# A change to a kernel

A Trainium2 kernel in raw Bass. Each change is traced through the code before it is run; then its result is given, and at the end why.

## The inputs

The reference program's inputs, by name, type and shape:

~~~text
L0_attn_x: float32 [32, 256, 128]
L0_attn_wq: float32 [128, 1024]
L0_attn_wk_down: float32 [128, 64]
L0_attn_wv_down: float32 [128, 64]
L0_attn_wk_up: float32 [32, 128]
L0_attn_wv_up: float32 [32, 128]
L0_attn_wo: float32 [1024, 128]
L0_ffn_switch_w: float32 [128, 8]
L0_ffn_switch_b: float32 [8]
L0_ffn_w1: float32 [8, 128, 512]
L0_ffn_b1: float32 [8, 512]
L0_ffn_w2: float32 [8, 512, 128]
L0_ffn_b2: float32 [8, 128]
L1_attn_w_qkv: float32 [384, 128]
L1_attn_w_out: float32 [128, 128]
L1_attn_b_out: float32 [128]
L1_ffn_w_gate: int32 [384, 128]
L1_ffn_w_up: int32 [384, 128]
L1_ffn_w_down: int32 [128, 384]
L2_attn_ln_gamma: float32 [128]
L2_attn_ln_beta: float32 [128]
L2_attn_W_in: float32 [128, 512]
L2_attn_b_in: float32 [512]
L2_attn_conv_w: float32 [256, 3]
L2_attn_conv_b: float32 [256]
L2_attn_W_delta: float32 [256, 256]
L2_attn_b_delta: float32 [256]
L2_attn_W_out: float32 [256, 128]
L2_attn_b_out: float32 [128]
L2_ffn_W1: float32 [8, 512, 128]
L2_ffn_b1: float32 [8, 512]
L2_ffn_W2: float32 [8, 128, 512]
L2_ffn_b2: float32 [8, 128]
L3_attn_w_in: float32 [256, 128]
L3_attn_b_in: float32 [256]
L3_attn_w_a: float32 [128, 1, 32]
L3_attn_b_a: float32 [128]
L3_attn_w_b: float32 [128, 1, 32]
L3_attn_b_b: float32 [128]
L3_attn_w_out: float32 [128, 256]
L3_attn_b_out: float32 [128]
L3_ffn_wqkv: float32 [2, 128, 1536]
L3_ffn_q_scale: float32 [2, 64]
L3_ffn_k_scale: float32 [2, 64]
L3_ffn_wo: float32 [2, 512, 128]
L3_ffn_ln_g: float32 [2, 128]
L3_ffn_ln_b: float32 [2, 128]
L3_ffn_w1: float32 [2, 128, 682]
L3_ffn_b1: float32 [2, 682]
L3_ffn_w2: float32 [2, 341, 128]
L3_ffn_b2: float32 [2, 128]
~~~

## The kernel

This version passes the check below. Parts that the changes do not touch are left out, as marked.

~~~python
import itertools
from contextlib import ExitStack
import numpy as np
import concourse.bass as bass
from concourse import mybir
F32 = mybir.dt.float32
I32 = mybir.dt.int32
U32 = mybir.dt.uint32
BF16 = mybir.dt.bfloat16
ALU = mybir.AluOpType
ACT = mybir.ActivationFunctionType
AX = mybir.AxisListType
P = 128
B, T = 32, 256
N = B * T
C = 512
ROUNDS = N // (2 * C)
PAIRS = B // 2
EPS = 1e-5
NEG = -3.0e38
PRIME = 64
# ... lines 22 to 31 left out
class Step:
    def __init__(self, sem, by):
        self.sem, self.by, self.base, self.per = sem, by, by * PRIME, 0
        self.inc = (sem, by)
    def at(self, i, n=0):
        first = self.base + (n + 1) * self.by
        return (self.sem, i * (self.per * self.by) + first)
class Stage:
    def __init__(self, rounds, early=(), **per):
        self.rounds, self.early, self.per = rounds, early, per
    def __enter__(self):
        for name, per in self.per.items():
            STEPS[name].per = per
            STEPS[name].base += (name in self.early) * per * STEPS[name].by
    def __exit__(self, *_):
        for name, per in self.per.items():
            STEPS[name].base += self.rounds * per * STEPS[name].by
            STEPS[name].per = 0
STEPS = {}
NUMBER = []
COMPUTE = [
    "mean", "centered", "squared", "variance", "deviation", "logged", "scaled", "normed", "copied",
    "projected", "freed_act", "freed_dve", "scores", "masked", "rowmax", "exps", "turned", "turned_sb",
    "mixed", "rowsum", "widened", "attended", "table", "sumsq", "rnorm", "straight", "crossed", "rotated", "unit",
    "up", "act_a", "act_b", "gated", "down", "silu", "weighed", "added", "prep", "prep_sb",
    "m1", "m2", "m3", "m4", "v1", "v2", "v3", "v4", "v5", "v6", "v7", "v8", "v9", "a1", "a2", "a3",
    "a4", "g1", "g2", "g3", "g4", "g5", "t_add", "first",
# ... lines 59 to 64 stand in the diff
def cols(i, u, width, parts=2):
    return bass.ds(i * (parts * width) + u * width, width)
def build(nc, a, out):
    ctx = ExitStack()
    with ctx:
        def keep(name, shape, dt=F32):
            return ctx.enter_context(nc.sbuf_tensor(name, shape, dt))
        STEPS.clear()
        NUMBER.clear()
        for n in COMPUTE:
            STEPS[n] = Step(ctx.enter_context(nc.semaphore(n)), 1)
        for n in MOVES:
            STEPS[n] = Step(ctx.enter_context(nc.semaphore(n)), 16)
        for n in POOL_MOVES:
            STEPS[n] = Step(ctx.enter_context(nc.semaphore(n)), 16)
            STEPS[n].base = 0
        m = {
            "x": keep("x_res", [P, N]),
            "xn": keep("xn", [P, N + T]),
            "s": keep("s_branch", [P, N]),
            "ident": keep("ident", [P, P]),
            "mean": keep("mean_matrix", [P, P]),
# ... lines 87 to 91 left out
        ps = ctx.enter_context(nc.psum_tensor("banks", [P, 8, C], F32))
        start(nc, m, a)
        first_layer(nc, ps, m, a)
        layer_norm(nc, ps, m, m["x"], m["xn"])
        linear_attention(nc, ps, m, a)
        integer_ffn(nc, ps, m, a)
        layer_norm(nc, ps, m, m["x"], m["xn"])
        layer_norm(nc, ps, m, m["xn"], m["s"], (a["L2_attn_ln_gamma"], a["L2_attn_ln_beta"]))
        scan_mixer(nc, ps, m, a)
        grouped_ffn(nc, ps, m, a)
        layer_norm(nc, ps, m, m["x"], m["xn"])
        conv_mixer(nc, ps, m, a)
        for layer in range(DEPTH):
            local_attention(nc, ps, m, a, layer)
            with nc.sbuf_tensor(f"h_norm{layer}", [P, N], F32) as h:
                layer_norm(nc, ps, m, m["xn"], h, (a["L3_ffn_ln_g"][layer], a["L3_ffn_ln_b"][layer]), shifted=True)
                gelu_ffn(nc, ps, m, a, layer, h)
        finish(nc, m, out)
def on_chip(nc, mem):
    NUMBER.append(len(NUMBER))
    return lambda name, *shape, dt=F32: mem.enter_context(nc.sbuf_tensor(f"{name}_{NUMBER[-1]}", list(shape), dt))
def bank(ps, n, *shape):
    size = int(np.prod(shape))
    v = ps[:, n, 0:size]
    if len(shape) == 1:
        return v
    names = "abc"[:len(shape)]
    return v.rearrange(f"p ({' '.join(names)}) -> p {' '.join(names)}", **dict(zip(names[1:], shape[1:])))
def start(nc, m, a):
    S = STEPS
    with nc.Block() as block:
# ... lines 123 to 127 left out
        def _(pool):
# ... lines 129 to 135 left out
            pool.wait_ge(S["g1"].sem, PRIME + 2)
            pool.affine_select(out=m["ident"][:], in_=m["ident"][:], compare_op=ALU.not_equal, fill=1.0,
                               base=0, pattern=[[-1, P]], channel_multiplier=1)
            for qb in range(2):
                pool.affine_select(out=m["causal"][:, qb, :], in_=m["causal"][:, qb, :], compare_op=ALU.is_ge,
                                   fill=NEG, base=qb * P, pattern=[[-1, T]], channel_multiplier=1)
                last = pool.affine_select(out=m["band"][:, qb, :], in_=m["band"][:, qb, :], compare_op=ALU.is_ge,
                                          fill=NEG, base=qb * P, pattern=[[-1, T]], channel_multiplier=1)
            last.then_inc(S["g1"].sem, 1)
            pool.wait_ge(S["g1"].sem, PRIME + 3)
# ... lines 146 to 151 left out
    S = STEPS
# ... lines 153 to 162 left out
    S = STEPS
    R = ROUNDS
    with ExitStack() as mem:
        gate = on_chip(nc, mem)("gate", P, 2, C)
        with Stage(R, silu=2, weighed=2, added=2), nc.Block() as block:
# ... lines 168 to 173 left out
                        act.wait_ge(S["first"].sem, PRIME)
# ... lines 175 to 185 left out
                        sp.wait_ge(S["first"].sem, PRIME)
# ... lines 187 to 189 left out
    S = STEPS
# ... lines 191 to 195 left out
def layer_norm(nc, ps, m, src, dst, affine=None, shifted=False):
    S, W = STEPS, 4
    R = N // (W * C)
    with ExitStack() as mem:
        buf = on_chip(nc, mem)
# ... lines 201 to 209 left out
        with Stage(R, mean=W, centered=W, squared=W, variance=W, logged=W, deviation=W, scaled=W, normed=W,
                   copied=W), nc.Block() as block:
# ... lines 212 to 214 left out
                    pool.memset(hs[:], 0.0).then_inc(S["first"].sem, 1)
                    pool.wait_ge(S["first"].sem, S["first"].base + 1)
# ... lines 217 to 275 left out
def shift_in(pool, dst, src, i, u, width, free, parts=2, first=None):
    S = STEPS
    seqs = width // T
    pool.wait_ge(*free)
    pool.wait_ge(S["first"].sem, PRIME)
    for b in range(seqs):
        at = (i * (parts * width) + u * width if first is None else first) + b * T
        pool.tensor_copy(dst[0:64, b, :], src[0:64, bass.ds(at, T)])
        last = pool.tensor_copy(dst[64:128, b, 1:T], src[64:128, bass.ds(at, T - 1)])
# ... lines 285 to 300 left out
        buf = on_chip(nc, mem)
# ... lines 302 to 330 left out
def first_norm(nc, ps, m, a, r, w, rows, sorted_x):
    S, R = STEPS, ROUNDS * 2
    with ExitStack() as mem:
        buf = on_chip(nc, mem)
        xc, sq, sd = buf("ln_xc", P, 4, C), buf("ln_sq", P, 4, C), buf("ln_sd", P, 2, C)
        both, sb, zeros = buf("ident_switch", P, P + EXPERTS), buf("switch_b", P, EXPERTS), buf("zero_rows", P, 8, P)
# ... lines 337 to 342 left out
        def tokens(c):
            return slice(c * C, (c + 1) * C)
        def tile_bank(c, k):
            return 4 + 2 * (c % 2) + k // 2, (k % 2) * (P + EXPERTS)
        with Stage(R, mean=1, centered=1, squared=1, variance=1, logged=1, deviation=1, normed=1, turned=1, turned_sb=1,
# ... lines 348 to 351 left out
                pool.memset(zeros[:], 0.0).then_inc(S["g5"].sem, 1)
# ... lines 353 to 356 left out
                sp.wait_ge(S["g5"].sem, S["g5"].base + 1)
# ... lines 358 to 361 left out
            def _(pe):
                pe.wait_ge(S["g5"].sem, S["g5"].base + 1)
                for c in range(R + 4):
# ... lines 365 to 373 left out
                    if c >= 4:
                        pe.wait_ge(*S["normed"].at(c, -4))
                        pe.wait_ge(*S["v1"].at(c, -6))
                        for k in range(4):
                            b, at = tile_bank(c, k)
                            first = (c - 4) * C + k * P
# ... lines 380 to 417 left out
                        dve.tensor_tensor(m["xn"][:, tokens(c - 2)], xc[:, (c - 2) % 4], sd[:, c % 2], ALU.mult)\
# ... lines 419 to 421 left out
        with Stage(1, prep=1, prep_sb=1), nc.Block() as block:
# ... lines 423 to 439 left out
                dve.tensor_scalar(w["wq"][:].rearrange("p c l -> p (c l)"), ps[:, 0, 0:2 * P], float(P) ** -0.5, None,
                                  ALU.mult)
                dve.tensor_copy(w["wv"][:], bank(ps, 1, 2, P)).then_inc(*S["prep_sb"].inc)
def latent_attention(nc, ps, m, w, first_pair, pairs, move, weights):
    S = STEPS
    W = 3 * P
    with ExitStack() as mem:
        buf = on_chip(nc, mem)
        wq, wk, wv, wvd, hide, one = (w[n] for n in ("wq", "wk", "wv", "wvd", "hide", "one"))
        xf = buf("xf", P, 2, T)
# ... lines 450 to 515 left out
        with Stage(pairs, **names), Stage(1, moved0=TOK), nc.Block() as block:
# ... lines 517 to 563 left out
                            pool.tensor_copy(xf[:, u], m["xn"][:, at:at + T]).then_inc(*S["copied"].inc)
# ... lines 565 to 571 left out
            def _(act):
                act.preload_act_table_set("exp_and_others")
                def exps(i, j):
# ... lines 575 to 579 left out
                    for e in range(2):
                        head = 4 * c + 2 * s + e
                        for qb in range(2):
                            span = slice(qb * P, P + qb * T)
                            last = act.activation(pr[:, j % 2, e, span], ps[:, 2 * s + e, span], ACT.Exp,
                                                  bias=nm[:, s, qb, e:e + 1], accum_out=sums[:, u, qb, head:head + 1])
# ... lines 586 to 608 left out
                                act.wait_ge(S["first"].sem, PRIME)
# ... lines 610 to 649 left out
    S = STEPS
    E = EXPERTS
    with ExitStack() as mem:
        buf = on_chip(nc, mem)
# ... lines 654 to 656 left out
        before, ones = buf("before", P, P), buf("ones", P, E * TOK)
# ... lines 658 to 664 left out
        with Stage(1, v1=25, a1=1, m1=1), nc.Block() as block:
# ... lines 666 to 673 left out
                pool.memset(ones[:], 1.0).then_inc(S["g5"].sem, 1)
                pool.wait_ge(S["g5"].sem, S["g5"].base + 1)
                pool.tensor_copy(nums[:], ints[:])
                pool.affine_select(out=before[:], in_=before[:], compare_op=ALU.is_ge, fill=0.0, base=-1,
                                   pattern=[[1, P]], channel_multiplier=-1).then_inc(S["g5"].sem, 1)
            @block.tensor
            def _(pe):
                pe.wait_ge(S["g5"].sem, S["g5"].base + 2)
# ... lines 682 to 691 left out
                dve.wait_ge(S["g5"].sem, S["g5"].base + 2)
# ... lines 693 to 751 left out
def expert_tiles(nc, ps, m, r, up_w, down_w, bias2, sorted_x, sorted_y):
    S = STEPS
    R, LAG = TILES // 8, 2
    with ExitStack() as mem:
        buf = on_chip(nc, mem)
# ... lines 757 to 759 left out
        with Stage(R, made, turned=2, copied=2, up=8, gated=8, act_a=8, down=8, added=8, g1=8, g2=8, fetched0=1,
# ... lines 761 to 768 left out
                        sp.wait_ge(S["first"].sem, PRIME)
                        sp.dma_start(tile_rows(sorted_y, i * 8 + 4 * u, 4), ys[:, u]).then_inc(*S[f"stored{u}"].inc)
                        sp.wait_ge(*S["turned"].at(i, u - 1))
                        sp.wait_ge(S["first"].sem, PRIME)
# ... lines 773 to 785 left out
            def _(pe):
                pass_over(pe, "turned", 0, 1)
                turn(pe, -1, 1)
                with pe.Fori(0, R) as i:
                    for n in range(8 + LAG):
                        if n < 8:
                            pe.wait_ge(*S["g1"].at(i, n - 1))
                            if n % 4 == 0:
                                pe.wait_ge(*S["copied"].at(i, n // 4 - 1))
# ... lines 795 to 811 left out
            def _(pool):
                with pool.Fori(0, R) as i:
                    for n in range(8):
                        e = pool.value_load(r["tile"][0:1, bass.ds(i * 8 + n, 1)], min_val=0, max_val=EXPERTS - 1)
                        pool.wait_ge(*S["added"].at(i, n - 4))
                        pool.wait_ge(S["first"].sem, PRIME)
# ... lines 818 to 820 left out
            def take_w1(act, i, n):
# ... lines 822 to 824 left out
                act.wait_ge(S["first"].sem, PRIME)
# ... lines 826 to 837 left out
            def keep_turned(dve, i, event):
                dve.wait_ge(*S["turned"].at(i, event))
                dve.wait_ge(*S["up"].at(i, 3 if event else -1))
                dve.tensor_copy(xt[:, 1 - event], ps[:, 0]).then_inc(*S["copied"].inc)
            @block.vector
            def _(dve):
                pass_over(dve, "copied", 0, 1)
                dve.wait_ge(*S["turned"].at(-1, 1))
                dve.tensor_copy(xt[:, 0], ps[:, 0]).then_inc(*S["copied"].inc)
                with dve.Fori(0, R) as i:
                    for n in range(8 + LAG):
                        if n < 8:
                            dve.wait_ge(*S["up"].at(i, n))
                            dve.wait_ge(*S["down"].at(i, n - 4))
                            dve.tensor_tensor(hs[:, n % 4], bank(ps, 2 + n % 2, FT0, P),
                                              w1[:, n % 2, FF0:].unsqueeze(2).to_broadcast([P, FT0, P]), ALU.add)\
                                .then_inc(*S["gated"].inc)
                        d = n - LAG
                        if d >= 0:
# ... lines 857 to 859 left out
                            dve.tensor_tensor(ys[:, d // 4, d % 4], ps[:, 4 + d % 2, 0:P], w2[:, d % 4, FF0:], ALU.add)\
# ... lines 861 to 865 left out
def gate_tokens(nc, ps, m, r, got):
    S, R = STEPS, ROUNDS * 2
    with ExitStack() as mem:
        gate = on_chip(nc, mem)("gate", P, 2, C)
        with Stage(R, silu=1, turned=1, weighed=1, added=1), nc.Block() as block:
            @block.scalar
            def _(act):
                act.preload_act_table_set("silu_and_others")
                for c in range(R):
                    for k in range(4):
                        t = 4 * c + k
                        last = act.activation(got[:, t], got[:, t], ACT.Silu, scale=r["prob"][:, t:t + 1])
                    last.then_inc(*S["silu"].inc)
            @block.tensor
            def _(pe):
                for c in range(R):
                    pe.wait_ge(*S["silu"].at(c, 0))
                    pe.wait_ge(*S["weighed"].at(c, -4))
                    for k in range(4):
                        mm = pe.transpose(ps[:, c % 4, k * P:(k + 1) * P], got[:, 4 * c + k], m["ident"][:])
                    mm.then_inc(*S["turned"].inc)
            @block.vector
            def _(dve):
                for c in range(R + 1):
                    if c < R:
                        dve.wait_ge(*S["turned"].at(c, 0))
                        dve.wait_ge(*S["added"].at(c, -2))
                        dve.tensor_tensor(gate[:, c % 2], ps[:, c % 4], m["s"][:, c * C:(c + 1) * C], ALU.mult)\
                            .then_inc(*S["weighed"].inc)
                    if c >= 1:
                        x = m["x"][:, (c - 1) * C:c * C]
# ... lines 897 to 917 stand in the diff
                pool.affine_select(out=view, in_=view, compare_op=ALU.is_ge, fill=0.0, base=0,
                                   pattern=[[-HD1, P // HD1], [0, HD1]], channel_multiplier=1)\
                    .then_inc(S["g5"].sem, 1)
                pool.wait_ge(S["g5"].sem, S["g5"].base + 2)
# ... lines 922 to 1018 stand in the diff
    FT = HID1 // P
    with ExitStack() as mem:
        buf = on_chip(nc, mem)
        raw = buf("raw", P, 3, HID1, dt=I32)
        w = buf("w_deq", P, 3, HID1)
        sg, hd, gate = buf("silu_gate", P, 2, C), buf("hid1", P, 2, C), buf("gate", P, 2, C)
        load(nc, [(raw[:, 0], a["L1_ffn_w_gate"]), (raw[:, 1], a["L1_ffn_w_up"]),
                  (raw[:, 2].rearrange("p (f d) -> p f d", f=FT),
                   a["L1_ffn_w_down"].rearrange("(f p) d -> p f d", p=P))])
        with Stage(R, up=2 * FT, act_a=2 * FT, gated=2 * FT, m1=2 * FT, silu=2, weighed=2, added=2), nc.Block() as block:
            @block.tensor
            def _(pe):
                pe.wait_ge(S["g5"].sem, S["g5"].base + 2)
                with pe.Fori(0, R) as i:
                    for u in range(2):
                        for f in range(FT + 1):
                            h = FT * u + f
                            if f < FT:
                                pe.wait_ge(*S["gated"].at(i, h - 2))
                                for g in range(2):
                                    mm = pe.matmul(ps[:, 2 * (h % 2) + g, :], w[:, g, f * P:(f + 1) * P],
                                                   m["xn"][:, cols(i, u, C)], start=True, stop=True)
                                mm.then_inc(*S["up"].inc)
                            if f >= 1:
# ... lines 1043 to 1047 left out
                                mm.then_inc(*S["m1"].inc)
            @block.scalar
            def _(act):
                act.preload_act_table_set("silu_and_others")
                with act.Fori(0, R) as i:
                    for u in range(2):
# ... lines 1054 to 1057 left out
                        act.wait_ge(*S["m1"].at(i, FT * (u + 1) - 1))
# ... lines 1059 to 1061 left out
            def _(dve):
                dve.tensor_copy(w[:], raw[:]).then_inc(S["g5"].sem, 1)
                dve.wait_ge(S["g5"].sem, S["g5"].base + 1)
                dve.tensor_scalar(w[:], w[:], float(np.float32(1.0 / 127.0)), None, ALU.mult).then_inc(S["g5"].sem, 1)
                with dve.Fori(0, R) as i:
                    for u in range(2):
                        for h in range(FT * u, FT * (u + 1)):
                            dve.wait_ge(*S["act_a"].at(i, h))
                            dve.wait_ge(*S["m1"].at(i, h - 2))
# ... lines 1071 to 1075 left out
def scan_mixer(nc, ps, m, a):
    S, R = STEPS, 2 * ROUNDS
    IT = INNER // P
    E = T + 1
    with ExitStack() as mem:
        buf = on_chip(nc, mem)
        win, wdel, wout = buf("win2", P, 2 * INNER), buf("wdel", P, IT, INNER), buf("wout2", P, IT, P)
        bin_, cw, cb = buf("bin2", P, 2 * IT), buf("cw", P, IT, TAPS2), buf("cb", P, IT)
        bdel, bout = buf("bdel", P, IT), buf("bout2", P, 1)
# ... lines 1085 to 1098 left out
        def tokens(c):
            return slice(c * C, (c + 1) * C)
# ... lines 1101 to 1104 left out
        with Stage(1, prep=3, prep_sb=1, value_ps=R, high_ps=R, padded=R, tapped=R, convolved=R, value=2 * R, gate_ps=2 * R, gate=2 * R, delta_ps=2 * R, tanh=2 * R, delta=2 * R,
                   b_scan=2 * R, swept=2 * R, both=2 * R, fused=2 * R, o_ps=R, added=R), nc.Block() as block:
            @block.tensor
            def _(pe):
# ... lines 1109 to 1134 left out
                def project(c):
                    pe.wait_ge(*S["fused"].at(0, IT * c + 1))
                    pe.wait_ge(*S["added"].at(0, c - 2))
                    for n in range(IT):
                        mm = pe.matmul(ps[:, 6 + c % 2], wout[:, n], fu[:, c % 2, n], start=(n == 0), stop=(n == IT - 1))
                    mm.then_inc(*S["o_ps"].inc)
# ... lines 1141 to 1152 left out
            def _(act):
# ... lines 1154 to 1164 left out
                for c in range(R):
# ... lines 1166 to 1168 left out
                    act.activation(val[:, c % 2, 0], ps[:, 0], ACT.Silu, bias=conv_b[:, 0:1]).then_inc(*S["value"].inc)
# ... lines 1170 to 1187 left out
            def _(pool):
# ... lines 1189 to 1192 left out
                for c in range(R):
                    for q in range(IT):
# ... lines 1195 to 1197 left out
                        pool.tensor_scalar(dl[:, c % 2, q, :, 0:T], by_seq(th[:, c % 2, q]), 0.5, 0.5, ALU.mult, ALU.add)\
                            .then_inc(*S["delta"].inc)
            @block.vector
            def _(dve):
                rows = cwrow[:].rearrange("p (e k) -> p k e", k=TAPS2)[:, :, 0:P]
                first, second = m["ident"][:, 0:1], m["ident"][:, 1:2]
                dve.tensor_tensor(wtap[:], win[:, 0:P].unsqueeze(1).to_broadcast([P, TAPS2, P]), rows, ALU.mult)
                dve.tensor_scalar(wout[:], wout[:], -0.25, None, ALU.mult)
                dve.tensor_scalar(half_b[:, 0], bin_[:, IT:], 0.5, None, ALU.mult)
                dve.tensor_scalar(half_b[:, 1], bdel[:], 0.5, None, ALU.mult)
                dve.scalar_tensor_tensor(minus[:], first, -1.0, second, ALU.mult, ALU.subtract)
                dve.scalar_tensor_tensor(edge[:], rows[:, 1], first, rows[:, 0], ALU.mult, ALU.add)
                dve.tensor_tensor(tap2[:], bin_[:, 1:2], cw[:, 1, 2:3], ALU.mult)
                dve.tensor_reduce(conv_b[:], cw[:, 0], AX.X, ALU.add).then_inc(*S["prep"].inc)
                dve.wait_ge(*S["prep"].at(0, 0))
                dve.scalar_tensor_tensor(edge[:], edge[:], minus[:, 0:1], brow[:, 0:P], ALU.mult, ALU.mult)
                dve.tensor_tensor(tap2[:], tap2[:], cb[:, 1:2], ALU.add)
                dve.tensor_tensor(conv_b[:], conv_b[:], bin_[:, 0:1], ALU.mult).then_inc(*S["prep"].inc)
                dve.wait_ge(*S["prep"].at(0, 1))
                dve.tensor_tensor(conv_b[:], conv_b[:], cb[:, 0:1], ALU.add).then_inc(*S["prep"].inc)
                dve.wait_ge(*S["prep_sb"].at(0, 0))
                def out(c):
                    dve.wait_ge(*S["o_ps"].at(0, c))
                    dve.scalar_tensor_tensor(m["s"][:, tokens(c)], ps[:, 6 + c % 2], bout[:, 0:1], m["xn"][:, tokens(c)],
                                             ALU.add, ALU.add).then_inc(*S["added"].inc)
                def convolve(c):
                    done = cv[:, c % 2]
                    dve.wait_ge(*S["padded"].at(0, c))
                    dve.scalar_tensor_tensor(by_seq(done), vp[:, c % 2, :, 1:1 + T], cw[:, 1, 1:2], by_seq(done),
                                             ALU.mult, ALU.add).then_inc(*S["tapped"].inc)
                    dve.wait_ge(*S["tapped"].at(0, c))
                    dve.scalar_tensor_tensor(by_seq(done), vp[:, c % 2, :, 0:T], cw[:, 1, 0:1], by_seq(done),
                                             ALU.mult, ALU.add).then_inc(*S["convolved"].inc)
                convolve(0)
                for c in range(R):
                    for q in range(IT):
                        dve.wait_ge(*S["tanh"].at(0, IT * c + q))
# ... lines 1235 to 1244 stand in the diff
                        dve.wait_ge(*S["delta"].at(0, IT * c + q))
                        dve.tensor_tensor_scan(flat(sc[:, q, 0]), d, b, 0.0, ALU.mult, ALU.add)
                        dve.tensor_tensor_scan(flat(sc[:, q, 1])[:, ::-1], d[:, ::-1], b[:, ::-1], 0.0, ALU.mult, ALU.add)\
                            .then_inc(*S["swept"].inc)
                    for q in range(IT):
                        dve.wait_ge(*S["swept"].at(0, IT * c + q))
                        dve.tensor_tensor(sc[:, q, 0, :, 0:T], sc[:, q, 0, :, 0:T], sc[:, q, 1, :, 0:T], ALU.add)\
                            .then_inc(*S["both"].inc)
                    for q in range(IT):
                        dve.wait_ge(*S["both"].at(0, IT * c + q))
                        dve.wait_ge(*S["gate"].at(0, IT * c + q))
                        dve.wait_ge(*S["o_ps"].at(0, c - 2))
                        dve.scalar_tensor_tensor(by_seq(fu[:, c % 2, q]), by_seq(gt[:, c % 2, q]), 1.0, sc[:, q, 0, :, 0:T],
                                                 ALU.add, ALU.mult).then_inc(*S["fused"].inc)
                out(R - 1)
def grouped_ffn(nc, ps, m, a):
    S = STEPS
    R = GROUPS // 2
    IT = INTER // P
    with ExitStack() as mem:
        buf = on_chip(nc, mem)
# ... lines 1266 to 1268 left out
        gate = buf("gate", P, 2, C)
        with Stage(R, fetched0=4, fetched1=4, m1=2, v1=2, m2=4, silu=4, weighed=4, added=4), nc.Block() as block:
            @block.sync
            def _(sp):
                with sp.Fori(0, R) as i:
                    for u in range(2):
                        g = i * 2 + u
                        sp.wait_ge(*S["v1"].at(i, u - 2))
                        for dst, src in ((w1[:, u], a["L2_ffn_W1"][bass.ds(g, 1)].rearrange(
# ... lines 1278 to 1282 left out
                            sp.wait_ge(S["first"].sem, PRIME)
                            sp.dma_start(dst, src).then_inc(*S[f"fetched{u}"].inc)
            @block.tensor
            def _(pe):
                with pe.Fori(0, R) as i:
                    for u in range(2):
# ... lines 1289 to 1295 left out
                        mm.then_inc(*S["m1"].inc)
                    for u in range(2):
                        pe.wait_ge(*S["v1"].at(i, u))
                        for c in range(2):
                            k = 2 * u + c
                            pe.wait_ge(*S["silu"].at(i, k - 2))
                            pe.matmul(ps[:, 2 + k % 2, :], wc[:, u], m["xn"][:, bass.ds(i * (4 * C) + k * C, C)],
                                      start=True, stop=True).then_inc(*S["m2"].inc)
            @block.scalar
            def _(act):
                act.preload_act_table_set("silu_and_others")
                with act.Fori(0, R) as i:
                    for k in range(4):
                        act.wait_ge(*S["m2"].at(i, k))
# ... lines 1310 to 1313 left out
            def _(dve):
                with dve.Fori(0, R) as i:
                    for u in range(2):
                        dve.wait_ge(*S["m1"].at(i, u))
                        dve.wait_ge(*S["silu"].at(i, 2 * u + 1 - 4))
                        dve.tensor_tensor(bc[:, u:u + 1], ps[:, u, P:P + 1], b2[:, u:u + 1], ALU.add)
                        dve.tensor_copy(wc[:, u], ps[:, u, 0:P]).then_inc(*S["v1"].inc)
                    for k in range(4):
# ... lines 1322 to 1324 left out
                        dve.tensor_tensor(gate[:, k % 2], gate[:, k % 2], at, ALU.mult).then_inc(*S["weighed"].inc)
                        dve.wait_ge(*S["weighed"].at(i, k))
                        dve.tensor_tensor(x, x, gate[:, k % 2], ALU.add).then_inc(*S["added"].inc)
def conv_mixer(nc, ps, m, a):
    S = STEPS
    SEQS, K = 16, T // BLK
    R = B // SEQS
    ZS, OUTS = SEQS, SEQS // 2
    CS = C // (SEQS * K)
    SETS = BLK // CS
    with ExitStack() as mem:
        buf = on_chip(nc, mem)
# ... lines 1337 to 1339 left out
        win, wout = (m["causal"][:, q].rearrange("p (q e) -> p q e", q=2) for q in range(2))
# ... lines 1341 to 1345 left out
        with nc.Block() as block:
            @block.vector
            def _(dve):
                dve.memset(toep[:, 0], 0.0).then_inc(S["g5"].sem, 1)
            @block.gpsimd
            def _(pool):
                pool.memset(toep[:, 1], 0.0).then_inc(S["g5"].sem, 1)
# ... lines 1353 to 1356 left out
        W = 3 * BLK
# ... lines 1358 to 1366 left out
        with Stage(R, m1=ZS, a1=ZS, v1=ZS, m2=2 * SETS, v2=2 * SETS, a2=SETS, v3=SETS, v4=OUTS, m3=OUTS, a3=OUTS), \
# ... lines 1368 to 1406 left out
                        act.wait_ge(S["first"].sem, PRIME)
# ... lines 1408 to 1410 left out
            def _(dve):
# ... lines 1412 to 1418 left out
                def gate(i, g):
                    dve.wait_ge(*S["a2"].at(i, g))
                    for q in range(2):
                        last = dve.tensor_tensor(zt[:, q, g * CS:(g + 1) * CS],
# ... lines 1423 to 1426 left out
                with dve.Fori(0, R) as i:
# ... lines 1428 to 1439 left out
                    for k in range(OUTS):
                        dve.wait_ge(*S["m3"].at(i, k - 2))
                        for q in range(2):
                            seqs = zt[:, q, :, 2 * k:2 * k + 2]
                            last = dve.transpose(ob[:, k % 2, q].rearrange("p (b k t) -> p b k t", b=2, k=K),
# ... lines 1445 to 1447 left out
QT_AT, OUT_AT, Q_AT, KT_AT, K_AT, V_AT, OT_AT = range(7)
def local_attention(nc, ps, m, a, layer):
    S = STEPS
    QW = HEADS * DH
    R = TOK // 4
    with ExitStack() as mem:
        buf = on_chip(nc, mem)
# ... lines 1455 to 1461 left out
        va, vm = buf("v_tok", P, 4, QW), buf("v_mixed", P, QW)
# ... lines 1463 to 1486 left out
        def pe_scores(pe, i, k):
            tb, b0 = k % 2, 2 * (k % 2)
# ... lines 1489 to 1513 left out
        def pe_mix(pe, i, k, h):
            tb = k % 2
# ... lines 1516 to 1533 left out
        def pe_turn_qk(pe, i, k, j, name):
# ... lines 1535 to 1537 left out
            for c in range(4):
                first = (name == "kt") * QW + c * P
# ... lines 1540 to 1544 left out
        per.update(copied=2, v_mixed=2, g2=2, exps=8, turned=8, turned_sb=8, mixed=8)
        with Stage(R, **per), nc.Block() as block:
            @block.gpsimd
            def _(pool):
                pool.memset(hf[:], 0.0).then_inc(S["g5"].sem, 1)
                pool.wait_ge(S["g5"].sem, S["g5"].base + 2)
                for tb in range(2):
                    for w in range(2):
                        pool.tensor_tensor(tab[:, tb, 2 * w], rope[:, tb, 2 * w], qks[:, w], ALU.mult)
                        last = pool.tensor_tensor(
# ... lines 1555 to 1557 left out
                last.then_inc(S["g5"].sem, 1)
                pool.wait_ge(S["g5"].sem, S["g5"].base + 3)
                def slot(i, k):
# ... lines 1561 to 1570 left out
                    if here(i, k + 2):
                        heads = by_head(st[:, k % 2, QW:])
# ... lines 1573 to 1576 left out
                    if k % 2 == 0 and here(i, k + 4):
                        first = (i * 2 + k // 2 + 2) * T
# ... lines 1579 to 1582 left out
                    if here(i, k + 3):
# ... lines 1584 to 1587 left out
                        for w in range(2):
                            at = slice(w * QW, (w + 1) * QW)
                            last = pool.tensor_tensor(
# ... lines 1591 to 1632 left out
            def _(act):
                act.preload_act_table_set("natural_log_exp_and_others")
                def exps(i, k, h):
# ... lines 1636 to 1639 left out
                    for n in range(4):
                        head = 4 * h + n
                        c, par = divmod(head, 2)
                        last = act.activation(pr[:, k % 2, head], ps[:, 2 * (k % 2) + par, c * P:(c + 1) * P], ACT.Exp,
                                              scale=rn[:, k % 4, head:head + 1], bias=nm[:, k % 2, 4 * par + c:4 * par + c + 1],
# ... lines 1645 to 1691 left out
            def _(dve):
# ... lines 1693 to 1699 left out
                dve.wait_ge(S["g5"].sem, S["g5"].base + 3)
# ... lines 1701 to 1704 left out
                def slot(i, k):
# ... lines 1706 to 1726 left out
                    if here(i, k - 3):
                        xn = m["xn"][:, bass.ds((i * 4 + k - 3) * P, P)]
                        dve.wait_ge(*S["o_ps"].at(i, k - 3))
                        dve.wait_ge(S["first"].sem, PRIME)
# ... lines 1731 to 1736 left out
                        dve.tensor_scalar(ss[:], ss[:], 1e-24, None, ALU.max).then_inc(*S["v1"].inc)
# ... lines 1738 to 1745 left out
                    if here(i, k + 3):
# ... lines 1747 to 1750 left out
                        for w in range(2):
                            at = slice(w * QW, (w + 1) * QW)
                            last = dve.tensor_tensor(by_head(st[:, n, at]), by_head(qk[:, n, at]),
# ... lines 1754 to 1757 left out
def gelu_ffn(nc, ps, m, a, layer, h_in):
    S, R = STEPS, ROUNDS
    FT = 3
    with ExitStack() as mem:
        buf = on_chip(nc, mem)
# ... lines 1763 to 1766 left out
        with Stage(R, up=2 * FT, act_a=2 * FT, gated=2 * FT, m1=2 * FT, added=2), nc.Block() as block:
# ... lines 1768 to 1787 left out
            def _(act):
                act.preload_act_table_set("gelu_and_others")
                with act.Fori(0, R) as i:
                    for h in range(2 * FT):
                        act.wait_ge(*S["up"].at(i, h))
                        act.wait_ge(*S["gated"].at(i, h - 2))
                        act.activation(gg[:, h % 2], ps[:, 2 * (h % 2) + 1, :], ACT.Gelu,
                                       bias=b1[:, 1, h % FT:h % FT + 1]).then_inc(*S["act_a"].inc)
            @block.vector
            def _(dve):
                with dve.Fori(0, R) as i:
                    for u in range(2):
# ... lines 1800 to 1804 left out
                        xn = m["xn"][:, cols(i, u, C)]
# ... lines 1806 to 1808 left out
def rope_tables():
# ... lines 1810 to 1812 left out
    base = (half + 0.4 * DH) / (1.4 * DH)
    scale = base[None, :] ** ((t - T // 2) / float(WINDOW // 2))[:, None]
    freqs, scale = np.concatenate([freqs, freqs], -1), np.concatenate([scale, scale], -1)
# ... lines 1816 to 1854 left out
~~~

## The check

Each version is built for the chip and then run in the instruction-level simulator with its race detector on. The run must end, and the outputs must be finite and agree with the reference within bounds. A version can fail by a data race, a semaphore race, a deadlock, NaN or inf, wrong values, a read of memory that it has not written, or a refusal by the build. The simulator fills memory that was never written with NaN and refuses most reads of bytes that still belong to an earlier tile.

## Change 1, to the kernel above

~~~diff
--- before.py
+++ after.py
@@ -59,6 +59,8 @@
     "spread", "spread_sb", "q_ps", "q_sb", "k_ps", "k_sb", "v_ps", "v_sb", "o_ps", "o_sb",
     "v_mixed", "rawmax", "qt_ps", "qt_sb", "kt_ps", "kt_sb", "ot_ps", "ot_sb",
     "value_ps", "high_ps", "padded", "tapped", "convolved", "value", "gate_ps", "gate", "delta_ps", "tanh", "delta", "b_scan", "swept", "both", "fused",
+    "kv_ps", "k_exp", "k_relu", "q_exp", "q_relu", "k_phi", "q_phi", "heads_ps", "k_sum", "k_heads", "kv_heads", "num_ps",
+    "den_ps", "den", "z_inv",
 ]
 MOVES = ["loaded", "stored", "fetched0", "fetched1", "stored0", "stored1"]
 POOL_MOVES = ["moved0", "moved1"]
@@ -897,21 +899,31 @@
                         dve.wait_ge(*S["weighed"].at(c, -1))
                         dve.tensor_tensor(x, x, gate[:, (c - 1) % 2], ALU.add).then_inc(*S["added"].inc)
 def linear_attention(nc, ps, m, a):
-    S = STEPS
+    S, R = STEPS, 2 * ROUNDS
+    KV_AT, Q_AT, HEADS_AT, DEN_AT, OUT_AT = 0, 2, 3, 5, 6
     with ExitStack() as mem:
         buf = on_chip(nc, mem)
         wq, wout, bout, blocks = buf("wqkv1", P, 3 * P), buf("wout1", P, P), buf("bout1", P, 1), buf("blocks", P, P)
-        xf, ks, kx, kp = buf("xf", P, 2, T), buf("k_min", P, 2, 2, P), buf("k_exp", P, 2, 2, P), buf("k_phi", P, 2, 2, P)
-        va = buf("v_one", P, 2, 2, P + 1)
-        qs, qx, qp = buf("q_min", P, 2, T), buf("q_exp", P, 2, T), buf("q_phi", P, 2, T)
-        kv, kd = buf("kv_heads", P, 2, P), buf("k_heads", P, 2, P)
-        z, y = buf("z_inv", P, 2, T), buf("y1", P, 2, T)
+        ke, kr, kp = buf("k_exp", P, 2, 4, P), buf("k_relu", P, 2, 4, P), buf("k_phi", P, 2, 4, P)
+        qe, qr, qp = buf("q_exp", P, 2, C), buf("q_relu", P, 2, C), buf("q_phi", P, 2, C)
+        va = buf("v_one", P, 2, 4, P + 1)
+        kv, ksum, kd = buf("kv_heads", P, 2, 2, P), buf("k_sum", P, 2, 2), buf("k_heads", P, 2, 2, P)
+        z, y = buf("z_inv", P, 2, C), buf("y1", P, 2, C)
+        tiny = buf("tiny", P, 1)
         load(nc, [(wq[:], a["L1_attn_w_qkv"]), (wout[:], a["L1_attn_w_out"]), (bout[:], column(a["L1_attn_b_out"]))])
-        with Stage(PAIRS, copied=2, projected=2, m1=2, m2=2, m3=2, m4=2, v1=2, v2=2, v3=2, v4=2, v5=2, v6=2, v7=2,
-                   v8=2, a1=2, a2=2, a3=2, a4=2), nc.Block() as block:
+        def tokens(c):
+            return slice(c * C, (c + 1) * C)
+        def num_bank(c):
+            return 4 + 3 * (c % 2)
+        def heads_ps(b):
+            return ps[:, HEADS_AT, b * (P + 1):(b + 1) * (P + 1)]
+        with Stage(1, kv_ps=R, q_ps=R, k_exp=R, k_relu=R, v_sb=R, q_exp=R, q_relu=R, k_phi=R, q_phi=R, heads_ps=R,
+                   k_sum=R, k_heads=R, kv_heads=R, num_ps=R, den_ps=R, den=R, z_inv=R, weighed=R, o_ps=R,
+                   o_sb=R), nc.Block() as block:
             @block.gpsimd
             def _(pool):
                 pool.memset(va[:], 1.0)
+                pool.memset(tiny[:], 1e-6)
                 pool.memset(blocks[:], 1.0).then_inc(S["g5"].sem, 1)
                 pool.wait_ge(S["g5"].sem, S["g5"].base + 1)
                 view = blocks[:].rearrange("p (h d) -> p h d", d=HD1)
@@ -922,97 +934,130 @@
                 pool.affine_select(out=view, in_=view, compare_op=ALU.is_ge, fill=0.0, base=HD1 - 1,
                                    pattern=[[HD1, P // HD1], [0, HD1]], channel_multiplier=-1)\
                     .then_inc(S["g5"].sem, 1)
-                with pool.Fori(0, PAIRS) as i:
-                    for u in range(2):
-                        pool.wait_ge(*S["m1"].at(i, u - 2))
-                        pool.wait_ge(S["first"].sem, PRIME)
-                        pool.tensor_copy(xf[:, u], m["xn"][:, cols(i, u, T)]).then_inc(*S["copied"].inc)
             @block.tensor
             def _(pe):
-                with pe.Fori(0, PAIRS) as i:
-                    for u in range(2):
-                        pe.wait_ge(*S["copied"].at(i, u))
-                        pe.wait_ge(*S["v3"].at(i, u - 2))
-                        pe.wait_ge(*S["a2"].at(i, u - 2))
-                        for tb in range(2):
-                            mm = pe.matmul(ps[:, u, tb * 2 * P:(tb + 1) * 2 * P], xf[:, u, tb * P:(tb + 1) * P],
-                                           wq[:, P:3 * P], start=True, stop=True)
-                        mm.then_inc(*S["projected"].inc)
-                        pe.wait_ge(*S["v6"].at(i, u - 2))
-                        pe.wait_ge(*S["v8"].at(i, u - 2))
-                        pe.matmul(ps[:, 2 + u, 0:T], wq[:, 0:P], xf[:, u], start=True, stop=True)\
-                            .then_inc(*S["m1"].inc)
-                    for u in range(2):
-                        pe.wait_ge(*S["v3"].at(i, u))
-                        pe.wait_ge(*S["a2"].at(i, u))
-                        pe.wait_ge(*S["v5"].at(i, u - 2))
-                        for tb in range(2):
-                            mm = pe.matmul(ps[:, 4 + u, 0:P + 1], kp[:, u, tb], va[:, u, tb], start=(tb == 0),
-                                           stop=(tb == 1))
-                        mm.then_inc(*S["m2"].inc)
-                    for u in range(2):
-                        pe.wait_ge(*S["v6"].at(i, u))
-                        pe.wait_ge(*S["v5"].at(i, u))
-                        pe.wait_ge(*S["v8"].at(i, u - 2))
-                        pe.wait_ge(*S["a4"].at(i, u - 2))
-                        pe.matmul(ps[:, 6 + u, 0:T], kv[:, u], qp[:, u], start=True, stop=True)
-                        pe.matmul(ps[:, 6 + u, T:2 * T], kd[:, u], qp[:, u], start=True, stop=True)\
-                            .then_inc(*S["m3"].inc)
-                    for u in range(2):
-                        pe.wait_ge(*S["v8"].at(i, u))
-                        pe.matmul(ps[:, 6 + u, 0:T], wout[:], y[:, u], start=True, stop=True)\
-                            .then_inc(*S["m4"].inc)
+                def sum_heads(c):
+                    pe.wait_ge(*S["k_phi"].at(0, c))
+                    pe.wait_ge(*S["v_sb"].at(0, c))
+                    pe.wait_ge(*S["kv_heads"].at(0, c - 1))
+                    pe.wait_ge(*S["k_sum"].at(0, c - 1))
+                    for b in range(2):
+                        for t in range(2):
+                            mm = pe.matmul(heads_ps(b), kp[:, c % 2, 2 * b + t], va[:, c % 2, 2 * b + t], start=(t == 0),
+                                           stop=(t == 1))
+                    mm.then_inc(*S["heads_ps"].inc)
+                def project(c):
+                    pe.wait_ge(*S["weighed"].at(0, c))
+                    pe.wait_ge(*S["o_sb"].at(0, c - 1))
+                    pe.matmul(ps[:, OUT_AT], wout[:], y[:, c % 2], start=True, stop=True).then_inc(*S["o_ps"].inc)
+                def key_value(c):
+                    pe.wait_ge(*S["k_relu"].at(0, c - 1))
+                    pe.wait_ge(*S["v_sb"].at(0, c - 1))
+                    for t in range(4):
+                        mm = pe.matmul(ps[:, KV_AT + t // 2, t % 2 * 2 * P:(t % 2 + 1) * 2 * P],
+                                       m["xn"][:, c * C + t * P:c * C + (t + 1) * P], wq[:, P:3 * P], start=True, stop=True)
+                    mm.then_inc(*S["kv_ps"].inc)
+                def query(c):
+                    pe.wait_ge(*S["q_relu"].at(0, c - 1))
+                    pe.matmul(ps[:, Q_AT], wq[:, 0:P], m["xn"][:, tokens(c)], start=True, stop=True).then_inc(*S["q_ps"].inc)
+                def attend(c):
+                    pe.wait_ge(*S["q_phi"].at(0, c))
+                    pe.wait_ge(*S["kv_heads"].at(0, c))
+                    pe.wait_ge(*S["weighed"].at(0, c - 2))
+                    for b in range(2):
+                        at = slice(b * T, (b + 1) * T)
+                        mm = pe.matmul(ps[:, num_bank(c), at], kv[:, c % 2, b], qp[:, c % 2, at], start=True, stop=True)
+                    mm.then_inc(*S["num_ps"].inc)
+                    pe.wait_ge(*S["k_heads"].at(0, c))
+                    pe.wait_ge(*S["den"].at(0, c - 1))
+                    for b in range(2):
+                        at = slice(b * T, (b + 1) * T)
+                        mm = pe.matmul(ps[:, DEN_AT, at], kd[:, c % 2, b], qp[:, c % 2, at], start=True, stop=True)
+                    mm.then_inc(*S["den_ps"].inc)
+                for c in range(R + 3):
+                    if 1 <= c < R + 1:
+                        sum_heads(c - 1)
+                    if 3 <= c:
+                        project(c - 3)
+                    if c < R:
+                        key_value(c)
+                        query(c)
+                    if 1 <= c < R + 1:
+                        attend(c - 1)
             @block.scalar
             def _(act):
                 act.preload_act_table_set("exp_and_others")
-                with act.Fori(0, PAIRS) as i:
-                    for u in range(2):
-                        act.wait_ge(*S["v1"].at(i, u))
-                        act.wait_ge(*S["v3"].at(i, u - 2))
-                        act.activation(kx[:, u], ks[:, u], ACT.Exp).then_inc(*S["a1"].inc)
-                        act.wait_ge(*S["v2"].at(i, u))
-                        act.wait_ge(*S["v6"].at(i, u - 2))
-                        act.activation(qx[:, u], qs[:, u], ACT.Exp).then_inc(*S["a3"].inc)
-                    for u in range(2):
-                        act.wait_ge(*S["m4"].at(i, u))
-                        act.wait_ge(S["first"].sem, PRIME)
-                        act.activation(m["s"][:, cols(i, u, T)], ps[:, 6 + u, 0:T], ACT.Identity, bias=bout[:, 0:1])\
-                            .then_inc(*S["a4"].inc)
+                act.wait_ge(S["g5"].sem, S["g5"].base + 3)
+                def heads(c):
+                    act.wait_ge(*S["heads_ps"].at(0, c))
+                    act.wait_ge(*S["k_heads"].at(0, c - 2))
+                    act.activation(ksum[:, c % 2], ps[:, HEADS_AT, 0:2 * (P + 1)].rearrange("p (b d) -> p b d", b=2)[:, :, P],
+                                   ACT.Copy).then_inc(*S["k_sum"].inc)
+                    act.wait_ge(*S["k_sum"].at(0, c))
+                    act.wait_ge(*S["den_ps"].at(0, c - 2))
+                    for b in range(2):
+                        last = act.activation(kd[:, c % 2, b], blocks[:], ACT.Copy, scale=ksum[:, c % 2, b:b + 1])
+                    last.then_inc(*S["k_heads"].inc)
+                def out(c):
+                    act.wait_ge(*S["o_ps"].at(0, c))
+                    act.activation(m["s"][:, tokens(c)], ps[:, OUT_AT], ACT.Identity, bias=bout[:, 0:1])\
+                        .then_inc(*S["o_sb"].inc)
+                def features(c):
+                    both = ps[:, KV_AT:KV_AT + 2].rearrange("p n (t w d) -> p n t w d", t=2, w=2)
+                    pair = "p (n t) d -> p n t d"
+                    act.wait_ge(*S["kv_ps"].at(0, c))
+                    act.wait_ge(*S["k_phi"].at(0, c - 2))
+                    act.activation(ke[:, c % 2].rearrange(pair, n=2), both[:, :, :, 0], ACT.Exp).then_inc(*S["k_exp"].inc)
+                    act.activation(kr[:, c % 2].rearrange(pair, n=2), both[:, :, :, 0], ACT.Relu).then_inc(*S["k_relu"].inc)
+                    act.wait_ge(*S["heads_ps"].at(0, c - 2))
+                    act.activation(va[:, c % 2, :, 0:P].rearrange(pair, n=2), both[:, :, :, 1], ACT.Copy)\
+                        .then_inc(*S["v_sb"].inc)
+                    act.wait_ge(*S["q_ps"].at(0, c))
+                    act.wait_ge(*S["q_phi"].at(0, c - 2))
+                    act.activation(qe[:, c % 2], ps[:, Q_AT], ACT.Exp).then_inc(*S["q_exp"].inc)
+                    act.activation(qr[:, c % 2], ps[:, Q_AT], ACT.Relu).then_inc(*S["q_relu"].inc)
+                def denominator(c):
+                    act.wait_ge(*S["den_ps"].at(0, c))
+                    act.wait_ge(*S["weighed"].at(0, c - 2))
+                    act.activation(z[:, c % 2], ps[:, DEN_AT], ACT.Identity, bias=tiny[:, 0:1]).then_inc(*S["den"].inc)
+                for c in range(R + 3):
+                    if 1 <= c < R + 1:
+                        heads(c - 1)
+                    if 3 <= c:
+                        out(c - 3)
+                    if c < R:
+                        features(c)
+                    if 1 <= c < R + 1:
+                        denominator(c - 1)
             @block.vector
             def _(dve):
                 dve.wait_ge(S["g5"].sem, S["g5"].base + 3)
-                with dve.Fori(0, PAIRS) as i:
-                    for u in range(2):
-                        k_ps = bank(ps, u, 2, 2, P)[:, :, 0]
-                        dve.wait_ge(*S["projected"].at(i, u))
-                        dve.tensor_scalar(ks[:, u], k_ps, 0.0, None, ALU.min).then_inc(*S["v1"].inc)
-                        dve.wait_ge(*S["m2"].at(i, u - 2))
-                        dve.tensor_copy(va[:, u, :, 0:P], bank(ps, u, 2, 2, P)[:, :, 1]).then_inc(*S["a2"].inc)
-                        dve.wait_ge(*S["m1"].at(i, u))
-                        dve.tensor_scalar(qs[:, u], ps[:, 2 + u, 0:T], 0.0, None, ALU.min).then_inc(*S["v2"].inc)
-                    for u in range(2):
-                        k_ps = bank(ps, u, 2, 2, P)[:, :, 0]
-                        dve.wait_ge(*S["a1"].at(i, u))
-                        dve.wait_ge(*S["m2"].at(i, u - 2))
-                        dve.scalar_tensor_tensor(kp[:, u], k_ps, 0.0, kx[:, u], ALU.max, ALU.add)\
-                            .then_inc(*S["v3"].inc)
-                        dve.wait_ge(*S["a3"].at(i, u))
-                        dve.wait_ge(*S["m3"].at(i, u - 2))
-                        dve.scalar_tensor_tensor(qp[:, u], ps[:, 2 + u, 0:T], 0.0, qx[:, u], ALU.max, ALU.add)\
-                            .then_inc(*S["v6"].inc)
-                    for u in range(2):
-                        dve.wait_ge(*S["m2"].at(i, u))
-                        dve.tensor_tensor(kv[:, u], ps[:, 4 + u, 0:P], blocks[:], ALU.mult)
-                        dve.tensor_scalar(kd[:, u], blocks[:], ps[:, 4 + u, P:P + 1], None, ALU.mult)\
-                            .then_inc(*S["v5"].inc)
-                    for u in range(2):
-                        dve.wait_ge(*S["m3"].at(i, u))
-                        dve.tensor_scalar(z[:, u], ps[:, 6 + u, T:2 * T], 1e-6, None, ALU.add).then_inc(*S["v4"].inc)
-                        dve.wait_ge(*S["v4"].at(i, u))
-                        dve.reciprocal(z[:, u], z[:, u]).then_inc(*S["v7"].inc)
-                        dve.wait_ge(*S["v7"].at(i, u))
-                        dve.wait_ge(*S["m4"].at(i, u - 2))
-                        dve.tensor_tensor(y[:, u], ps[:, 6 + u, 0:T], z[:, u], ALU.mult).then_inc(*S["v8"].inc)
+                for c in range(R + 2):
+                    if 1 <= c < R + 1:
+                        n = c - 1
+                        dve.wait_ge(*S["k_sum"].at(0, n))
+                        dve.wait_ge(*S["num_ps"].at(0, n - 2))
+                        dve.tensor_tensor(kv[:, n % 2],
+                                          ps[:, HEADS_AT, 0:2 * (P + 1)].rearrange("p (b d) -> p b d", b=2)[:, :, 0:P],
+                                          blocks[:].unsqueeze(1).to_broadcast([P, 2, P]), ALU.mult)\
+                            .then_inc(*S["kv_heads"].inc)
+                    if 2 <= c:
+                        n = c - 2
+                        dve.wait_ge(*S["den"].at(0, n))
+                        dve.reciprocal(z[:, n % 2], z[:, n % 2]).then_inc(*S["z_inv"].inc)
+                        dve.wait_ge(*S["z_inv"].at(0, n))
+                        dve.wait_ge(*S["num_ps"].at(0, n))
+                        dve.wait_ge(*S["o_ps"].at(0, n - 2))
+                        dve.tensor_tensor(y[:, n % 2], ps[:, num_bank(n)], z[:, n % 2], ALU.mult).then_inc(*S["weighed"].inc)
+                    if c < R:
+                        dve.wait_ge(*S["k_relu"].at(0, c))
+                        dve.wait_ge(*S["heads_ps"].at(0, c - 2))
+                        dve.scalar_tensor_tensor(kp[:, c % 2], ke[:, c % 2], 1.0, kr[:, c % 2], ALU.min, ALU.add)\
+                            .then_inc(*S["k_phi"].inc)
+                        dve.wait_ge(*S["q_relu"].at(0, c))
+                        dve.wait_ge(*S["den_ps"].at(0, c - 2))
+                        dve.scalar_tensor_tensor(qp[:, c % 2], qe[:, c % 2], 1.0, qr[:, c % 2], ALU.min, ALU.add)\
+                            .then_inc(*S["q_phi"].inc)
         S["g5"].base += 3
 def integer_ffn(nc, ps, m, a):
     S, R = STEPS, ROUNDS
@@ -1235,10 +1280,10 @@
                         dve.scalar_tensor_tensor(bb[:, c % 2, q, :, 0:T], by_seq(th[:, c % 2, q]), 1.0,
                                                  by_seq(val[:, c % 2, q]), ALU.subtract, ALU.mult)\
                             .then_inc(*S["b_scan"].inc)
+                    if c + 1 < R:
+                        convolve(c + 1)
                     if c >= 1:
                         out(c - 1)
-                    if c + 1 < R:
-                        convolve(c + 1)
                     for q in range(IT):
                         d, b = flat(dl[:, c % 2, q]), flat(bb[:, c % 2, q])
                         dve.wait_ge(*S["b_scan"].at(0, IT * c + q))
~~~

### Trace

1. The diff, in order.
 - `COMPUTE` gains 15 names, `kv_ps` to `z_inv`.
 - `linear_attention`: `R = 2 * ROUNDS`, fixed bank numbers, wider buffers, new `ksum` and `tiny`, `xf` dropped, and `Stage(1, ...=R)`.
 - Pool: a `tiny` memset is added, and the `xf` copy loop goes.
 - PE: `sum_heads`, `project`, `key_value`, `query`, `attend`, unrolled over R+3.
 - ACT: `heads`, `out`, `features`, `denominator`.
 - DVE: mask into `kv`, reciprocal and weighting, `k_phi`, `q_phi`.
 - `scan_mixer`: `convolve(c + 1)` now stands before `out(c - 1)`.

2. Semaphores. `COMPUTE` had 96 names and now has 111. With 8 move names that is 119, under the 256 per core. None of the 15 repeats an old name. `STEPS[n] = Step(...)` covers each by loop. The priming lines in `start` are left out; `base = by * PRIME` is uniform for compute names, so nothing printed singles out the new ones.

3. Counts. ROUNDS = 8192 / 1024 = 8, so R = 16 and 16 * 512 = 8192 tokens. With a Stage of one round, `at(0, n)` asks for base + n + 1. For c=0, `at(0, c - 2)` asks for base - 1, already met. For c=2 it asks for base + 1, the first increment. Each name has one increment site, run 16 times: PE helpers run for 0..15 under `1 <= c < R + 1`, `c < R` and `3 <= c` with c up to 18. DVE's `2 <= c` ends at c=17, n=15. `__exit__` adds 16, which agrees. Each name is incremented by one engine only.

4. Bank map. KV in 0 and 1, Q in 2, HEADS in 3, num in `4 + 3 * (c % 2)` = 4 or 7, DEN in 5, OUT in 6: no overlap. HEADS needs 2 * 129 = 258 fp32, below 512. Can `start` for b=1 spoil b=0? The Trainium skill's PSUM page says `first_mm` clears bits of the bank, not data; the b=0 group has issued both matmuls before b=1 starts, so its sum is complete. The halves of num and DEN are single matmuls, so nothing accumulates there.

5. Bank reuse. Banks 0 and 1 are read only by ACT (exp, relu, copy), and PE waits for `k_relu` and `v_sb` of c-1. Bank 2: PE waits for `q_relu` of c-1, which follows the exp read on the FIFO ACT queue. Bank 3: ACT reads column 128 after `heads_ps`, DVE reads after `k_sum`, so the two readers are in sequence; PE returns after `kv_heads(c-1)` and `k_sum(c-1)`. Banks 4 and 7: `weighed(c-2)`. Bank 5: `den(c-1)`. Bank 6: `o_sb(c-1)`. Each collision question has a closing wait.

6. SBUF slots, c=2 onto slot 0. `ke` and `kr` wait for `k_phi(0)`. `va` waits for `heads_ps(0)`. `qe` and `qr` wait for `q_phi(0)`. `kp` waits for `heads_ps(0)`. `qp` waits for `den_ps(0)`, which trails the num matmuls too. `kv` waits for `num_ps(0)`, `ksum` for `k_heads(0)`, `kd` for `den_ps(0)`, `z` for `weighed(0)`, `y` for `o_ps(0)`. Same-engine reads after writes: `kd` uses `ksum` after `act.wait_ge(*S["k_sum"].at(0, c))`, and `y` uses the reciprocal after `z_inv`.

7. First writers. `va[..., P]` keeps the Pool's 1.0. Does PE order with that memset? ACT waits for g5 base+3 before its first `va` write, and PE waits for `v_sb`, so the chain reaches Pool. `tiny` is set before the `blocks` memset that increments g5; ACT's wait for +3 covers it. Pool keeps three increments and `base += 3` stands. DVE waits for the same value before reading `blocks`. The weights come from `load`, ahead of this block. `xn` is read directly by PE after the preceding layer norm block; the removed Pool loop carried waits only for `xf`.

8. Shapes. `both` is [P, 2, 2, 2, 128]; `both[:, :, :, 0]` is [P,2,2,128], tile t at bank t//2, offset (t%2)*256, matching `key_value`. `ke[:, c % 2]` is [P,4,128], split to [P,2,2,128]; `va` likewise with row 129. The `ksum` source is [P,2] at step 129. `blocks` broadcasts to [P,2,P]. A matmul output is at most 512 columns. DVE takes one PSUM tensor per instruction. No Pool operand is in PSUM. ACT's `scale=` is a [P,1] fp32 operand, which the skill's ScalarE page allows as a per-partition pointer.

9. Values. Sequence b of chunk c is tiles 2b and 2b+1, summed into `heads_ps(b)`, and queries `b*T` to `(b+1)*T` use `kv[:, c % 2, b]`. The old feature exp(min(x,0)) + max(x,0) becomes min(exp(x),1) + relu(x): for x<0 exp(x), for x>0 1+x, the same. Could exp overflow? That needs x near 88 from normalised inputs; the weights are not printed, but such size is implausible. The denominator still gains 1e-6 before the reciprocal. Exp, relu, copy and identity share the preloaded set.

10. Deadlock, middle trip c=5. PE `sum_heads(4)` needs `k_phi(4)`, DVE trip 4. `project(2)` needs `weighed(2)`, DVE trip 4. `key_value(5)` needs ACT trip 4. `attend(4)` needs `kv_heads(4)`: DVE trip 5 first, needing `k_sum(4)`, ACT trip 5 first, needing `heads_ps(4)`, already issued on PE. ACT `features(5)` needs `kv_ps(5)` and `q_ps(5)`, both before `attend(4)` on PE. `denominator(4)` needs `den_ps(4)`, whose `k_heads(4)` came first on ACT. DVE trip 5 weighs 3, needing `den(3)` from ACT trip 4. No edge points to a later trip. At c=16 features stop and `attend(15)` runs; at c=18 `project(15)` needs `weighed(15)` from DVE trip 17.

11. Space. Old buffers came to about 22 KiB, new ones about 40 KiB: 12 + 12 + 4 + 4 + 8. The printed residents `x`, `xn`, `s` are 97 KiB, and masks and weights add a few. That sits far under about 208 KiB, although a few resident lines are not shown.

12. `scan_mixer`. Could `convolve(c + 1)` wait on something that needs `added(c-1)`? The printed taker is `project(c)`, waiting `added(c - 2)`; the later one, `project(c + 1)`, needs `fused(c + 1)`, so it cannot precede `padded(c+1)` without hanging the old order too. `convolve` touches `cv` and `vp`, `out` touches bank 6/7 and `m["s"]`: disjoint, with their own waits moving along. The ACT and PE lines behind `padded` are left out.

13. Weighing. The riskiest new access is the pair of readers on bank 3, closed by DVE's `k_sum` wait and PE's `kv_heads(c-1)`. Next is PE's read of the ones column, closed through `v_sb` and g5. Remaining doubt lies in the unprinted `padded` producers and a builder rule on the Copy scale operand. No fault is traced, so the forecast is a pass.

Verdict before the run: it passes the check (chance of passing: 86 in 100).

### Result

The version passed the check. It also gave the right result on a Trainium2 chip.

## Why change 1 passed

A near version failed with a data race:

~~~text
PsumBankConflict: PSUM bank conflict (core 0): DVE READ(banks) and the earlier Activation READ(banks) both use PSUM bank 3, partitions 0-31, and nothing orders them: the earlier instruction is Activation instruction #952 and engine DVE is only synchronized with Activation instructions through #951.
Prior Instruction I-5939 : ACT Activation wait:S[k_heads]>=63 out=[dt.float32@k_sum_11_set:[[4, 128], [1, 2]]] in=[dt.float32@banks_set+1664:[[4096, 128], [129, 2]], 0, 1, 0] func=ActivationFunctionType.Copy  update:S[k_sum]++1
[cut]
~~~

From that version to this one:

~~~diff
--- before.py
+++ after.py
@@ -1036,5 +1036,5 @@
                     if 1 <= c < R + 1:
                         n = c - 1
-                        dve.wait_ge(*S["heads_ps"].at(0, n))
+                        dve.wait_ge(*S["k_sum"].at(0, n))
                         dve.wait_ge(*S["num_ps"].at(0, n - 2))
                         dve.tensor_tensor(kv[:, n % 2],
~~~

Bank 3 (`HEADS_AT`) has two readers. In `heads(c)` ACT copies column 128 of each half into `ksum`; DVE multiplies columns 0 to 127 by `blocks` into `kv`. Both reads become possible at `heads_ps(c)`. DVE is held back by `dve.wait_ge(*S["k_sum"].at(0, n))`. The increment of `k_sum` sits on ACT's read itself, so DVE starts after that read has completed; ACT itself waited for `heads_ps`, so PE's matmuls are ordered as well. PE rewrites the bank only after `kv_heads(c-1)` and `k_sum(c-1)`.

In the near version DVE waited for `heads_ps` instead, which orders it after PE only. The message names ACT #952, the read at `banks_set+1664` = 3 * 512 + 128, and says DVE is synchronized only through #951. Its wait `k_heads>=63` is 64 - 2 + 1, so this is chunk 0. The DVE instruction has no id; it is likely the `kv` multiply.

The deciding rule is in the message, and the Trainium skill's PSUM page agrees: two engines on one bank and quadrant collide even when both only read and the columns differ, and colliding readers mostly get wrong data. The near version on a chip: not run.

The trace in hindsight. The forecast was right. Step 5 decided it: it put the bank 3 readers "in sequence" through `k_sum`, and step 13 named that pair as the riskiest access. Recounted and agreeing: 96 + 15 = 111 names and 119 with the moves; 16 increments per name; 258 fp32 in bank 3; about 22 KiB against 40 KiB; `project(15)` at c=18 on `weighed(15)` from DVE trip 17. Step 12 rested partly on left-out `padded` lines, step 11 on unprinted residents, step 2 on unprinted priming, and step 9 on a guess about the size of the inputs. The pass settles these for the tested inputs, together with the doubt about Copy with a pointer `scale`.

To carry over. When a change lets two engines read different columns of one PSUM bank after the same matmul, check that one read is ordered after the other's completion (here by a wait on that read's own increment), because a wait on the matmul alone leaves the two reads unordered.
